# A change to a kernel

A Trainium2 kernel in raw Bass. Each change is traced through the code before it is run; then its result is given, and at the end why.

## The inputs

The reference program's inputs, by name, type and shape:

~~~text
x: float32 [512, 512]
src: int32 [16384]
dst: int32 [16384]
edge_type_4: int32 [16384]
edge_weight: float32 [16384]
L0_gnn_W: float32 [512, 512]
L0_gnn_b: float32 [512]
L0_gnn_diffusion_weights: float32 [4]
L1_gnn_W_self: float32 [512, 512]
L1_gnn_b_self: float32 [512]
L1_gnn_W_rel: float32 [4, 512, 512]
L1_gnn_b_rel: float32 [4, 512]
L1_gnn_ln1_g: float32 [512]
L1_gnn_ln1_b: float32 [512]
L1_gnn_ln2_g: float32 [512]
L1_gnn_ln2_b: float32 [512]
L1_gnn_W_ffn1: float32 [512, 1024]
L1_gnn_b_ffn1: float32 [1024]
L1_gnn_W_ffn2: float32 [1024, 512]
L1_gnn_b_ffn2: float32 [512]
L2_gnn_weight: float32 [512, 512]
L2_gnn_bias: float32 [512]
L3_gnn_Wl1: float32 [512, 512]
L3_gnn_bl1: float32 [512]
L3_gnn_Wr1: float32 [512, 512]
L3_gnn_Wl2: float32 [512, 512]
L3_gnn_bl2: float32 [512]
L3_gnn_Wr2: float32 [512, 512]
~~~

## The kernel

This version passes the check below. Parts that the changes do not touch are left out, as marked.

~~~python
from contextlib import ExitStack
import concourse.bass as bass
from concourse import mybir
F32 = mybir.dt.float32
F32R = mybir.dt.float32r
BF16 = mybir.dt.bfloat16
F16 = mybir.dt.float16
I32 = mybir.dt.int32
ALU = mybir.AluOpType
ACT = mybir.ActivationFunctionType
AX = mybir.AxisListType
PE, DVE = mybir.EngineType.PE, mybir.EngineType.DVE
P = 128
N = 512
D = 512
E = 16384
R = 4
NT = N // P
KT = D // P
CH = E // P
V = 3
WIDE = 8
DB = 16
NB = N // DB
# ... lines 25 to 31 stand in the diff
F1 = 2 * D
GT = F1 // P
EPS = 1e-5
HOPS = 3
assert N == D and E % P == 0 and CH == P and NT * R * WIDE == P and NT * OUT_R * COLS <= 512
def gnn_program(nc, x_in, src_in, dst_in, typ_in, wgt_in, w0_in, b0_in, dw_in, wself_in, bself_in, wrel_in, brel_in,
                g1_in, be1_in, g2_in, be2_in, wf1_in, bf1_in, wf2_in, bf2_in, w2_in, b2_in,
                wl1_in, bl1_in, wr1_in, wl2_in, bl2_in, wr2_in, out):
    with ExitStack() as keep:
        def sem(name):
            return keep.enter_context(nc.semaphore(name))
        def sb(name, shape, dt):
            return keep.enter_context(nc.sbuf_tensor(name, shape, dt))
        wall = sb("wall", [P, OUT_R, NT, N], F32)
        x = sb("x", [P, NT, D], F32)
        ident = sb("ident", [P, P], F32)
        ones = sb("ones", [P, P], F32)
        banks = keep.enter_context(nc.psum_tensor("bank", [P, 8, 512], F32))
        psum = [banks[:, i, :] for i in range(8)]
        eye = sb("eye", [P, 2 * N - P], BF16)
        eps = sb("eps", [P, 1], F32)
        slow_flag = sb("slow_flag", [P, 1], I32)
        def load_flag(engine, kind):
# ... lines 55 to 104 stand in the diff
        const_set, ident_ready, const_ready = sem("const_set"), sem("ident_ready"), sem("const_ready")
        eye_set, iota_ready = sem("eye_set"), sem("iota_ready")
        keys_ready, keys_t_ready, keys_out = sem("keys_ready"), sem("keys_t_ready"), sem("keys_out")
# ... lines 108 to 139 stand in the diff
            pool.wait_ge(const_set, 1)
            pool.affine_select(out=ident[:], in_=ident[:], compare_op=ALU.not_equal, fill=1.0, base=0,
                               pattern=[[-1, P]], channel_multiplier=1).then_inc(ident_ready, 1)
            pool.iota(due[:], pattern=[[0, 1]], base=0, channel_multiplier=PACE,
# ... lines 144 to 153 stand in the diff
                               pattern=[[-1, 2 * N - P]], channel_multiplier=1).then_inc(eye_set, 1)
        @block.scalar
        def _(act):
            act.dma_start(e_int[:, 1, :], src_in.rearrange(chunked, e=P)).then_inc(src_loaded, 16)
            act.dma_start(e_int[:, 2, :], typ_in.rearrange(chunked, e=P)).then_inc(typ_loaded, 16)
# ... lines 159 to 172 stand in the diff
                act.wait_ge(shift_ready, t + 1)
                act.activation(h[:, t, :], x[:, t, :], ACT.Relu, bias=shift[:, t:t + 1], scale=rstd[:, t:t + 1])\
                    .then_inc(h_ready, 1)
# ... lines 176 to 190 stand in the diff
            def link(*steps):
                for ins in steps:
                    links[0] += 1
                    ins.then_inc(chain_sem, 1)
                dve.wait_ge(chain_sem, links[0])
# ... lines 196 to 209 left out
            link(dve.tensor_scalar(bank_of, base, 7 * DB, 5, ALU.bitwise_and, ALU.logical_shift_left),
                 dve.tensor_scalar(col_of, base, DB - 2, None, ALU.bitwise_and),
# ... lines 212 to 223 stand in the diff
                 dve.tensor_tensor(check[:, 2:3], base, due[:], ALU.subtract))
            link(dve.tensor_scalar(check[:, 3:4], check[:, 0:1], float(WIDE - 1), None, ALU.is_gt),
# ... lines 226 to 253 left out
            def hots(g):
# ... lines 255 to 263 left out
                for v in range(V):
                    by = chunks(parts[:, v, :], g).unsqueeze(2).broadcast_to([P, G // 2, P, 2])
# ... lines 266 to 276 stand in the diff
                    hots(g)
# ... lines 278 to 280 left out
                    elif g == 1:
# ... lines 282 to 289 stand in the diff
                moments(3)
                scale_and_shift(3)
# ... lines 292 to 310 stand in the diff
                                              slow_key_t[:, bass.ds(c, 1)], slow_parts[:, v, bass.ds(c, 1)],
                                              ALU.is_equal, ALU.mult).then_inc(slow_ready, 1)
# ... lines 313 to 315 left out
                    for t in range(NT):
                        dve.tensor_copy(wall[:, bass.ds(r, 1), t, :].squeeze(1), psum[t]).then_inc(slow_out, 1)
# ... lines 318 to 323 stand in the diff
            pe.wait_ge(keys_ready, 3)
            for i in range(3):
# ... lines 326 to 332 stand in the diff
            pe.matmul(plan_bank[:, 2 * P:2 * P + 1], ones[:], check[:, 5:6], start=True, stop=False)
            pe.matmul(plan_bank[:, 2 * P:2 * P + 1], ones[:], check[:, 6:7], start=False, stop=True).then_inc(plan_t_ready, 1)
# ... lines 335 to 361 left out
            def chunk(c, at):
                s, a, j = c // G % RING, c % G // 2, c % 2
                place = flat[:, bass.ds(at, NT * OUT_R * COLS)].rearrange("p (h r d) -> p h r d", h=NT, r=OUT_R)
                for v in range(V):
                    pe.matmul(place[:, :, 0:R, 0:WIDE], wgt_hot[:, s, v, a, :, j], key_hot[:, s, a, :, j],
# ... lines 367 to 379 stand in the diff
                for g in range(CH // G):
# ... lines 381 to 383 left out
                    for c in range(g * G, (g + 1) * G):
                        for b in range(NB):
                            if opens(b) == c:
                                zero(b)
# ... lines 388 to 395 stand in the diff
                pe.wait_ge(slow_in, 2)
                for i in range(2):
# ... lines 398 to 407 stand in the diff
                            for v in range(V):
                                pe.matmul(psum[t], slow_src[:, t * P:(t + 1) * P], slow_key[:, v, :], start=False, stop=False)
                            ins = pe.matmul(psum[NT + t], slow_src[:, t * P:(t + 1) * P], slow_key[:, V, :],
# ... lines 411 to 442 stand in the diff
        w2 = place(0)
        sage_raw = [place(1), place(2), place(3), place(4)]
        agg_t = [place(6), place(7)]
# ... lines 446 to 459 stand in the diff
        bf1 = sb("bf1", [P, GT], F32)
        dw = sb("dw", [P, HOPS + 1], F32)
# ... lines 462 to 470 left out
        deg_root = sb("deg_root", [P, NT], F32)
# ... lines 472 to 486 stand in the diff
        NORMS = 5
        var_ready = [sem(f"var_ready{n}") for n in range(NORMS)]
        std_ready = [sem(f"std_ready{n}") for n in range(NORMS)]
# ... lines 490 to 500 stand in the diff
        sup_ready, sup_out, sup_hi, gcn_ready, gcn_out = (
# ... lines 502 to 505 left out
        split_hi, split_ready = [sem(f"split_hi{i}") for i in range(2)], [sem(f"split_ready{i}") for i in range(2)]
# ... lines 507 to 533 stand in the diff
            sp.dma_start(wf2, tiled(wf2_in)).then_inc(wf2_loaded, 16)
            sp.wait_ge(agg_ready, NT)
            sp.dma_start(sage_raw[0], tiled(wl1_in)).then_inc(sage_loaded[0], 16)
# ... lines 537 to 542 left out
            for m in range(NT):
                sp.wait_ge(sage_out[1], m + 1)
                sp.dma_start(out[m * P:(m + 1) * P, :], x[:, m, :]).then_inc(out_stored, 16)
# ... lines 546 to 570 stand in the diff
            for t in range(NT):
                pool.wait_ge(t_ready, use_of(H_FFN, t) + 1)
# ... lines 573 to 585 left out
        def _(act):
# ... lines 587 to 593 left out
            def empty(use, to):
                act.wait_ge(t_ready, use + 1)
                act.activation(to, t_bank[use % 2][:].rearrange("p (a n) -> p a n", n=to.shape[-1]) if len(to.shape) == 3
                               else t_bank[use % 2][:], ACT.Copy).then_inc(t_out, 1)
            def empty_h(what, t):
# ... lines 599 to 606 stand in the diff
                    act.wait_ge(hop_ready, (i - 1) * NT + m + 1)
                    act.activation(hi[i % 2][:, m, :], hop_bank[i][m][:], ACT.Copy, scale=inv_row[:, m:m + 1])\
# ... lines 609 to 667 left out
        def _(dve):
            links = [0]
            def link(ins):
                links[0] += 1
                ins.then_inc(chain_sem, 1)
                dve.wait_ge(chain_sem, links[0])
# ... lines 674 to 683 left out
            def affine_norm(n, t, rows, gain, plus, to):
                inverse_std(n, t)
                link(dve.scalar_tensor_tensor(rows, rows, mean_var[:, t, 0:1], gain, ALU.subtract, ALU.mult))
# ... lines 687 to 707 stand in the diff
                    if i < HOPS:
                        dve.wait_ge(hi_ready, i * NT + m + 1)
# ... lines 710 to 713 left out
                    dve.wait_ge(acc_ready, (i - 1) * NT + m + 1)
                    dve.scalar_tensor_tensor(h[:, m, :], rows[:], dw_inv[:, i - 1, m:m + 1], h[:, m, :], ALU.mult, ALU.add)\
# ... lines 716 to 728 stand in the diff
                dve.tensor_tensor(h[:, m, :], main[m][:], h[:, m, :], ALU.add).then_inc(self_out, 1)
# ... lines 730 to 733 left out
            dve.wait_ge(rel_rows_loaded, 16 * R)
            for r in range(R):
# ... lines 736 to 742 stand in the diff
            dve.wait_ge(wgt_deg_out, 1)
# ... lines 744 to 805 left out
        def _(pe):
# ... lines 807 to 821 left out
            def product(bank, pairs, start=True, stop=True):
                for i, (left, right) in enumerate(pairs):
                    ins = pe.matmul(bank, left, right, start=start and i == 0, stop=stop and i == len(pairs) - 1)
                return ins
            def tile(t):
                return slice(t * P, (t + 1) * P)
            def rows_by(weight, m):
                return [(h_t[:, k, tile(m)], weight[:, k, :]) for k in range(KT)]
            def transpose_counts(tiles):
                for t in tiles:
                    if t >= 2:
                        pe.wait_ge(adj_ready, NT + t - 1)
                    bank = misc_bank if t % 2 else cnt_bank
# ... lines 835 to 841 stand in the diff
                    ins = product(hop_bank[i][m][:], [(adj[:, s, tile(m)], part[src][:, s, :]) for part in (hi, lo)],
# ... lines 843 to 847 left out
                for s in range(NT):
                    if i == 1:
                        pe.wait_ge(adj_ready, s + 1)
# ... lines 851 to 872 stand in the diff
                    fill_h(H_REL, m + 1, h_ready[TO_REL])
                product(main[m][:], pairs[KT // 2:], start=False).then_inc(self_ready, 1)
            for r in range(R):
                pe.wait_ge(wrel_loaded[r], 16)
                for m in range(NT):
                    if r == 0:
                        pe.wait_ge(self_out, m + 1)
# ... lines 880 to 885 stand in the diff
                        if m == 0:
                            pe.wait_ge(msg_out, max(r * NT + s, (R - 1) * NT) + 1)
# ... lines 888 to 963 left out
            for layer in range(2):
# ... lines 965 to 982 left out
                        fill_h(what, m + 2, ready)
# ... lines 984 to 990 stand in the diff
# ... lines 991 to 1024 left out
~~~

## The check

Each version is built for the chip and then run in the instruction-level simulator with its race detector on. The run must end, and the outputs must be finite and agree with the reference within bounds. A version can fail by a data race, a semaphore race, a deadlock, NaN or inf, wrong values, a read of memory that it has not written, or a refusal by the build. The simulator fills memory that was never written with NaN and refuses most reads of bytes that still belong to an earlier tile.

## Change 1, to the kernel above

~~~diff
--- before.py
+++ after.py
@@ -25,7 +25,7 @@
 TAIL = DB - 2 + WIDE - DB
 COLS = DB + TAIL
 PACE = N // CH
-EARLY, LATE = 25, 28
+EARLY, LATE = 13, 28
 G = 16
 RING = 3
 OUT_R = R + 1
@@ -55,50 +55,73 @@
             return engine.to_reg(nc.values_load_multi_w_load_instructions(
                 slow_flag[0:1, 0:1], [kind], min_val=0, max_val=1,
                 skip_runtime_bounds_check_because="the chip writes 0 or 1")[1][0])
-        build_matrices(nc, sem, wall, x, ident, ones, eye, eps, slow_flag, load_flag, banks, psum, x_in, src_in, dst_in, typ_in,
-                       wgt_in, w0_in, b0_in)
-        run_blocks(nc, sem, wall, x, ident, ones, eye, eps, load_flag, psum, x_in, dw_in, wself_in, bself_in, wrel_in, brel_in,
+        slots = sb("slots", [P, 8, KT * D], F32)
+        h = sb("h", [P, NT, D], F32)
+        h_t = sb("h_t", [P, KT, N], F32)
+        adj = sb("adj", [P, NT, N], F32R)
+        cnt_r = sb("cnt_r", [P, NT, N], F32R)
+        both_ways = sb("both_ways", [P, 2, N], F32)
+        bias = sb("bias", [P, 6 + R, D], F32)
+        inv_cnt = sb("inv_cnt", [P, N], F32)
+        hi, lo = [sb("hi0", [P, NT, D], F32R), None], [sb("lo0", [P, NT, D], F32R), None]
+        ident_r = sb("ident_r", [P, P], F32R)
+        half_built, built, early_kept, late_kept = sem("half_built"), sem("built"), sem("early_kept"), sem("late_kept")
+        proj_out, hi_ready, lo_ready, sym_ready = sem("proj_out"), sem("hi_ready"), sem("lo_ready"), sem("sym_ready")
+        block = keep.enter_context(nc.Block())
+        build_matrices(nc, sem, sb, block, wall, x, ident, ones, eye, eps, slow_flag, load_flag, banks, psum, slots, h, h_t,
+                       both_ways, bias, inv_cnt, hi[0], lo[0], ident_r, cnt_r, half_built, built, early_kept, late_kept,
+                       proj_out, hi_ready, lo_ready, sym_ready, x_in, src_in, dst_in, typ_in, wgt_in, w0_in, b0_in)
+        run_blocks(nc, sem, block, wall, x, ident, ones, eye, eps, load_flag, psum, slots, h, h_t, adj, cnt_r, both_ways, bias,
+                   inv_cnt, hi, lo, built, proj_out, hi_ready, lo_ready, sym_ready,
+                   dw_in, wself_in, bself_in, wrel_in, brel_in,
                    g1_in, be1_in, g2_in, be2_in, wf1_in, bf1_in, wf2_in, bf2_in, w2_in, b2_in,
                    wl1_in, bl1_in, wr1_in, wl2_in, bl2_in, wr2_in, out)
-def build_matrices(nc, sem, wall, x, ident, ones, eye, eps, slow_flag, load_flag, banks, psum, x_in, src_in, dst_in, typ_in,
-                   wgt_in, w0_in, b0_in):
-    with ExitStack() as ctx:
-        def sb(name, shape, dt):
-            return ctx.enter_context(nc.sbuf_tensor(name, shape, dt))
-        e_int = sb("e_int", [P, 3, P], I32)
-        e_wgt = sb("e_wgt", [P, P], F32)
-        e_f32 = sb("e_f32", [P, 4, P], F32)
-        high_i = sb("high_i", [P, P], I32)
+def build_matrices(nc, sem, sb, block, wall, x, ident, ones, eye, eps, slow_flag, load_flag, banks, psum, slots, h, h_t,
+                   both_ways, bias, inv_cnt, hi0, lo0, ident_r, cnt_r, half_built, built, early_kept, late_kept,
+                   proj_out, hi_ready, lo_ready, sym_ready, x_in, src_in, dst_in, typ_in, wgt_in, w0_in, b0_in):
+    def carver(home, flat):
+        taken = [0]
+        def carve(dt, *shape):
+            size = 1
+            for n in shape:
+                size *= n
+            words = size if dt in (F32, I32) else size // 2
+            ap = flat[:, taken[0]:taken[0] + words]
+            taken[0] += words
+            assert taken[0] <= home, (taken[0], home)
+            if dt is not F32:
+                ap = ap.bitcast(dt)
+            names = " ".join(f"a{i}" for i in range(len(shape)))
+            return ap.rearrange(f"p ({names}) -> p {names}", **{f"a{i}": n for i, n in enumerate(shape)}) if len(shape) > 1 else ap
+        return carve
+    if True:
+        off_f = sb("off_f", [P, 1], F32)
+        check = sb("check", [P, 7], F32)
         base_i = sb("base_i", [P, 3], I32)
-        check = sb("check", [P, 7], F32)
-        off_f = sb("off_f", [P, 1], F32)
-        off_row = sb("off_row", [P, CH], I32)
         due = sb("due", [P, 1], F32)
-        iota_i = sb("iota_i", [P, N], I32)
-        pair_iota = sb("pair_iota", [P, P, 2], F16)
-        zeros = sb("zeros", [P, N], BF16)
-        keys_t = sb("keys_t", [P, 3, CH], F16)
-        parts = sb("parts", [P, V, CH], BF16)
-        rest = sb("rest", [P, 2, CH], F32)
-        lo_hot = sb("lo_hot", [P, RING, G // 2, P, 2], BF16)
-        key_hot = sb("key_hot", [P, RING, G // 2, P, 2], BF16)
-        cnt_hot = sb("cnt_hot", [P, RING, G // 2, NT * WIDE, 2], BF16)
-        wgt_hot = sb("wgt_hot", [P, RING, V, G // 2, P, 2], BF16)
-        tails = sb("tails", [P, OUT_R, NT, NB, TAIL], F32)
-        h = sb("h0", [P, NT, D], F32)
-        h_t = sb("h0_t", [P, KT, N], F32)
-        w0 = sb("w0", [P, KT, D], F32)
-        b0 = sb("b0", [1, D], F32)
+        b0 = wall[0:1, R, NT - 1, :]
         stats = sb("stats0", [P, NT, 6], F32)
         mean_var = sb("mean_var0", [P, NT, 2], F32)
         std, rstd, shift = (sb(f"{n}0", [P, NT], F32) for n in ("std", "rstd", "shift"))
         eps_root = sb("eps_root", [P, 1], F32)
-        slow_src = sb("slow_src", [P, N], BF16)
-        slow_key = sb("slow_key", [P, 1 + V, N], BF16)
-        slow_iota = sb("slow_iota", [P, R, N], F16)
-        slow_src_t = sb("slow_src_t", [P, CH], F32)
-        slow_key_t = sb("slow_key_t", [P, CH], F32)
-        slow_parts = sb("slow_parts", [P, V, CH], F32)
+        in_bias = carver(10 * D, bias[:].rearrange("p a n -> p (a n)"))
+        tails = in_bias(F32, OUT_R, NT, NB, TAIL)
+        w0 = bias[:, 0:KT, :]
+        e_int = in_bias(I32, 3, P)
+        e_wgt = in_bias(F32, P)
+        in_both = carver(2 * N, both_ways[:].rearrange("p a n -> p (a n)"))
+        iota_i, zeros = in_both(I32, N), in_both(BF16, N)
+        off_row, pair_iota = in_both(I32, CH), in_both(F16, P, 2)
+        in_inv = carver(N, inv_cnt[:])
+        keys_t, parts, high_i = in_inv(F16, 3, CH), in_inv(BF16, V, CH), in_inv(I32, P)
+        e_f32 = in_bias(F32, 4, P)
+        in_slots = carver(8 * KT * D, slots[:].rearrange("p a n -> p (a n)"))
+        lo_hot, key_hot = in_slots(BF16, RING, G // 2, P, 2), in_slots(BF16, RING, G // 2, P, 2)
+        cnt_hot, wgt_hot = in_slots(BF16, RING, G // 2, NT * WIDE, 2), in_slots(BF16, RING, V, G // 2, P, 2)
+        rest = in_slots(F32, 2, CH)
+        in_slow = carver(8 * KT * D, slots[:].rearrange("p a n -> p (a n)"))
+        slow_src, slow_key, slow_iota = in_slow(BF16, N), in_slow(BF16, 1 + V, N), in_slow(F16, R, N)
+        slow_src_t, slow_key_t, slow_parts = in_slow(F32, CH), in_slow(F32, CH), in_slow(F32, V, CH)
         dst_loaded, src_loaded, typ_loaded, wgt_loaded = (sem(f"{n}_loaded") for n in ("dst", "src", "typ", "wgt"))
         x_loaded = [sem(f"x{t}_loaded") for t in range(NT)]
         w0_loaded, b0_loaded = sem("w0_loaded"), sem("b0_loaded")
@@ -108,32 +131,33 @@
         plan_in, plan_t_ready, plan_ready = sem("plan_in"), sem("plan_t_ready"), sem("plan_ready")
         parts_ready, chain_sem = sem("parts_ready"), sem("build_chain")
         var_ready, std_ready, shift_ready, h_ready = sem("var0_ready"), sem("std0_ready"), sem("shift0_ready"), sem("h0_ready")
-        t_ready, t_out, proj_ready, proj_out = sem("h0_t_ready"), sem("h0_t_out"), sem("proj_ready"), sem("proj_out")
-        counts_t_ready = sem("counts_t_ready")
+        t_ready, t_out, proj_ready = sem("h0_t_ready"), sem("h0_t_out"), sem("proj_ready")
+        ident_r_ready = sem("ident_r_ready")
         lo_set, hots_ready, chunk_done = sem("lo_set"), sem("hots_ready"), sem("chunk_done")
-        block_out, tails_added = sem("block_out"), sem("tails_added")
+        block_out = sem("block_out")
         slow_in, slow_t_ready = sem("slow_in"), sem("slow_t_ready")
         slow_free, slow_ready, slow_sum, slow_out = sem("slow_free"), sem("slow_ready"), sem("slow_sum"), sem("slow_out")
         slow_cnt, slow_cnt_out = sem("slow_cnt"), sem("slow_cnt_out")
         t_bank, keys_bank, plan_bank, proj_bank = psum[0:2], psum[2], psum[3], psum[4:8]
         flat = banks[:].rearrange("p b n -> p (b n)")
         chunked = "(c e) -> c e"
+        most = slice(0, N - P)
+        last = slice(N - P, N)
         def opens(b):
             return max(0, -((LATE - b * DB) // PACE))
         def closes(b):
             return min(CH - 1, (b * DB + DB - 1 + EARLY) // PACE)
         def block_of(b):
             return psum[b % 8][:, 0:NT * OUT_R * COLS].rearrange("p (h r d) -> p h r d", h=NT, r=OUT_R)
-        block = ctx.enter_context(nc.Block())
         @block.sync
         def _(sp):
             sp.dma_start(e_int[:, 0, :], dst_in.rearrange(chunked, e=P)).then_inc(dst_loaded, 16)
             sp.dma_start(x[:, 0, :], x_in[0:P, :]).then_inc(x_loaded[0], 16)
-            sp.dma_start(e_wgt[:], wgt_in.rearrange(chunked, e=P)).then_inc(wgt_loaded, 16)
-            sp.dma_start(w0[:], w0_in.rearrange("(k p) n -> p k n", p=P)).then_inc(w0_loaded, 16)
+            sp.dma_start(e_wgt, wgt_in.rearrange(chunked, e=P)).then_inc(wgt_loaded, 16)
+            sp.dma_start(w0, w0_in.rearrange("(k p) n -> p k n", p=P)).then_inc(w0_loaded, 16)
             for t in range(1, NT):
                 sp.dma_start(x[:, t, :], x_in[t * P:(t + 1) * P, :]).then_inc(x_loaded[t], 16)
-            sp.dma_start(b0[:], b0_in.partition_broadcast(1)).then_inc(b0_loaded, 16)
+            sp.dma_start(b0, b0_in.partition_broadcast(1)).then_inc(b0_loaded, 16)
         @block.gpsimd
         def _(pool):
             pool.memset(ident[:], 0.0).then_inc(const_set, 1)
@@ -144,10 +168,10 @@
                       allow_small_or_imprecise_dtypes=True).then_inc(const_ready, 1)
             pool.memset(eps[:], EPS).then_inc(const_ready, 1)
             pool.memset(ones[:], 1.0).then_inc(const_ready, 1)
-            pool.iota(pair_iota[:], pattern=[[1, P], [0, 2]], base=0, channel_multiplier=0,
+            pool.iota(pair_iota, pattern=[[1, P], [0, 2]], base=0, channel_multiplier=0,
                       allow_small_or_imprecise_dtypes=True).then_inc(const_ready, 1)
-            pool.memset(zeros[:], 0.0).then_inc(const_ready, 1)
-            pool.iota(iota_i[:], pattern=[[1, N]], base=0, channel_multiplier=0).then_inc(iota_ready, 1)
+            pool.memset(zeros, 0.0).then_inc(const_ready, 1)
+            pool.iota(iota_i, pattern=[[1, N]], base=0, channel_multiplier=0).then_inc(iota_ready, 1)
             pool.memset(eye[:], 0.0).then_inc(eye_set, 1)
             pool.wait_ge(eye_set, 1)
             pool.affine_select(out=eye[:], in_=eye[:], compare_op=ALU.not_equal, fill=1.0, base=N - P,
@@ -159,14 +183,15 @@
             act.wait_ge(const_ready, 2)
             act.activation(eps_root[:], eps[:], ACT.Sqrt)
             act.wait_ge(keys_t_ready, 1)
-            act.activation(keys_t[:], keys_bank[:, 0:3 * P].rearrange("p (a c) -> p a c", a=3), ACT.Copy).then_inc(keys_out, 1)
+            act.activation(keys_t, keys_bank[:, 0:3 * P].rearrange("p (a c) -> p a c", a=3), ACT.Copy).then_inc(keys_out, 1)
             def empty(t):
                 act.wait_ge(t_ready, t + 1)
                 act.activation(h_t[:, :, t * P:(t + 1) * P], t_bank[t % 2].rearrange("p (k n) -> p k n", k=KT),
                                ACT.Copy).then_inc(t_out, 1)
             def keep_projection(m):
                 act.wait_ge(proj_ready, m + 1)
-                act.activation(x[:, m, :], proj_bank[m], ACT.Copy).then_inc(proj_out, 1)
+                act.activation(hi0[:, m, :], proj_bank[m], ACT.Copy).then_inc(hi_ready, 1)
+                act.activation(h[:, m, :], proj_bank[m], ACT.Copy).then_inc(proj_out, 1)
             for t in range(NT):
                 act.wait_ge(var_ready, t + 1)
                 act.activation(std[:, t:t + 1], mean_var[:, t, 1:2], ACT.Sqrt, bias=eps[:]).then_inc(std_ready, 1)
@@ -176,15 +201,23 @@
                 empty(t)
             for m in range(NT):
                 keep_projection(m)
+            act.activation(ident_r[:], ident[:], ACT.Copy).then_inc(ident_r_ready, 1)
             act.wait_ge(plan_ready, 2)
             slow = load_flag(act, mybir.EngineType.Activation)
+            def keep_early_counts():
+                act.wait_ge(half_built, 1)
+                act.activation(cnt_r[:, :, most], wall[:, R, :, most], ACT.Copy).then_inc(early_kept, 1)
             with act.If_eq(slow, 0):
-                for b in range(NB):
+                for b in range(NB - 1):
                     act.wait_ge(chunk_done, closes(b) + 1)
                     act.activation(wall[:, :, :, b * DB:(b + 1) * DB].rearrange("p r t d -> p t r d"),
                                    block_of(b)[:, :, :, 0:DB], ACT.Copy).then_inc(block_out, 1)
                     act.activation(tails[:, :, :, b, :].rearrange("p r t d -> p t r d"),
                                    block_of(b)[:, :, :, DB:COLS], ACT.Copy).then_inc(block_out, 1)
+                    if b == NB - 4:
+                        keep_early_counts()
+            with act.If_ne(slow, 0):
+                keep_early_counts()
         @block.vector
         def _(dve):
             links = [0]
@@ -212,12 +245,12 @@
                  dve.tensor_tensor(apart, dst, base.broadcast_to([P, P]), ALU.subtract))
             dve.tensor_tensor(off_f[:], bank_of, col_of, ALU.add).then_inc(plan_in, 1)
             dve.wait_ge(src_loaded, 16)
-            link(dve.tensor_scalar(high_i[:], src, N - P, None, ALU.bitwise_and))
-            dve.tensor_tensor(lo, src, high_i[:], ALU.subtract).then_inc(keys_ready, 1)
-            dve.scalar_tensor_tensor(cnt_key, high_i[:], float(WIDE) / P, apart, ALU.mult, ALU.add).then_inc(keys_ready, 1)
+            link(dve.tensor_scalar(high_i, src, N - P, None, ALU.bitwise_and))
+            dve.tensor_tensor(lo, src, high_i, ALU.subtract).then_inc(keys_ready, 1)
+            dve.scalar_tensor_tensor(cnt_key, high_i, float(WIDE) / P, apart, ALU.mult, ALU.add).then_inc(keys_ready, 1)
             dve.wait_ge(typ_loaded, 16)
             link(dve.scalar_tensor_tensor(key, typ, float(WIDE), apart, ALU.mult, ALU.add))
-            dve.scalar_tensor_tensor(key, high_i[:], float(R * WIDE) / P, key, ALU.mult, ALU.add).then_inc(keys_ready, 1)
+            dve.scalar_tensor_tensor(key, high_i, float(R * WIDE) / P, key, ALU.mult, ALU.add).then_inc(keys_ready, 1)
             dve.wait_ge(const_ready, 1)
             link(dve.tensor_reduce(check[:, 0:1], apart, AX.X, ALU.max),
                  dve.tensor_reduce(check[:, 1:2], apart, AX.X, ALU.min),
@@ -266,11 +299,14 @@
                     dve.tensor_tensor(wgt_hot[:, s, v], lo_hot[:, s], by, ALU.mult).then_inc(hots_ready, 1)
             def add_tails(q):
                 n = min(4, NB - 1 - 4 * q)
-                dve.wait_ge(block_out, 2 * (4 * q + n + 1))
+                dve.wait_ge(block_out, 2 * min(4 * q + n + 1, NB - 1))
                 first = (4 * q + 1) * DB
                 into = wall[:, :, :, first:first + (n - 1) * DB + DB].rearrange("p r t (b d) -> p (r t) b d", d=DB)[:, :, :, 0:TAIL]
-                dve.tensor_tensor(into, into, tails[:, :, :, 4 * q:4 * q + n, :].rearrange("p r t b d -> p (r t) b d"), ALU.add)\
-                    .then_inc(tails_added, 1)
+                return dve.tensor_tensor(into, into, tails[:, :, :, 4 * q:4 * q + n, :].rearrange("p r t b d -> p (r t) b d"),
+                                         ALU.add)
+            def split_projection(m):
+                dve.wait_ge(proj_out, m + 1)
+                dve.tensor_tensor(lo0[:, m, :], h[:, m, :], hi0[:, m, :].bitcast(F32), ALU.subtract).then_inc(lo_ready, 1)
             at_branch = links[0]
             with dve.If_eq(slow, 0):
                 for g in range(CH // G):
@@ -282,8 +318,15 @@
                         scale_and_shift(3)
                     elif g >= 4:
                         add_tails(g - 4)
-                for q in range(CH // G - 4, NB // 4):
-                    add_tails(q)
+                add_tails(NB // 4 - 4)
+                add_tails(NB // 4 - 3).then_inc(half_built, 1)
+                for m in range(NT - 1):
+                    split_projection(m)
+                add_tails(NB // 4 - 2)
+                split_projection(NT - 1)
+                dve.wait_ge(chunk_done, CH)
+                link(dve.tensor_copy(wall[:, :, :, N - DB:N].rearrange("p r t d -> p t r d"), block_of(NB - 1)[:, :, :, 0:DB]))
+                add_tails(NB // 4 - 1).then_inc(built, 1)
             with dve.If_ne(slow, 0):
                 links[0] = at_branch
                 scale_and_shift(2)
@@ -292,19 +335,19 @@
                 dve.tensor_copy(e_f32[:, 0, :], src).then_inc(slow_in, 1)
                 dve.scalar_tensor_tensor(e_f32[:, 1, :], typ, float(N), dst, ALU.mult, ALU.add).then_inc(slow_in, 1)
                 dve.wait_ge(iota_ready, 1)
-                link(dve.tensor_copy(slow_iota[:, 0, :], iota_i[:]))
+                link(dve.tensor_copy(slow_iota[:, 0, :], iota_i))
                 for r in range(1, R):
                     link(dve.tensor_scalar(slow_iota[:, r, :], slow_iota[:, 0, :], float(r * N), None, ALU.add))
                 dve.wait_ge(parts_ready, 1)
-                link(dve.tensor_copy(slow_parts[:], parts[:]))
+                link(dve.tensor_copy(slow_parts, parts))
                 dve.wait_ge(slow_t_ready, 2)
-                link(dve.tensor_copy(slow_src_t[:], keys_bank[:, 0:P]))
-                link(dve.tensor_copy(slow_key_t[:], keys_bank[:, P:2 * P]))
-                dve.memset(slow_src[:], 0.0).then_inc(slow_free, 1)
+                link(dve.tensor_copy(slow_src_t, keys_bank[:, 0:P]))
+                link(dve.tensor_copy(slow_key_t, keys_bank[:, P:2 * P]))
+                dve.memset(slow_src, 0.0).then_inc(slow_free, 1)
                 with dve.Fori(0, R) as r:
                     with dve.Fori(0, CH) as c:
                         dve.wait_ge(slow_free, r * CH + c + 1)
-                        dve.tensor_scalar(slow_src[:], slow_iota[:, 0, :], slow_src_t[:, bass.ds(c, 1)], None, ALU.is_equal)\
+                        dve.tensor_scalar(slow_src, slow_iota[:, 0, :], slow_src_t[:, bass.ds(c, 1)], None, ALU.is_equal)\
                             .then_inc(slow_ready, 1)
                         for v in range(V):
                             dve.tensor_scalar(slow_key[:, v, :], slow_iota[:, bass.ds(r, 1), :].squeeze(1),
@@ -318,6 +361,13 @@
                 dve.wait_ge(slow_cnt, 1)
                 for t in range(NT):
                     dve.tensor_copy(wall[:, R, t, :], psum[NT + t]).then_inc(slow_cnt_out, 1)
+                for m in range(NT):
+                    split_projection(m)
+                dve.wait_ge(slow_cnt_out, NT)
+                dve.memset(slow_src, 0.0).then_inc(half_built, 1)
+                dve.memset(slow_src, 0.0).then_inc(built, 1)
+            dve.wait_ge(built, 1)
+            dve.tensor_copy(cnt_r[:, :, last], wall[:, R, :, last]).then_inc(late_kept, 1)
         @block.tensor
         def _(pe):
             pe.wait_ge(ident_ready, 1)
@@ -326,7 +376,7 @@
                 ins = pe.transpose(keys_bank[:, i * P:(i + 1) * P], e_f32[:, i, :], ident[:])
             ins.then_inc(keys_t_ready, 1)
             pe.wait_ge(wgt_loaded, 16)
-            pe.transpose(plan_bank[:, 0:P], e_wgt[:], ident[:]).then_inc(plan_t_ready, 1)
+            pe.transpose(plan_bank[:, 0:P], e_wgt, ident[:]).then_inc(plan_t_ready, 1)
             pe.wait_ge(plan_in, 3)
             pe.wait_ge(const_ready, 3)
             pe.transpose(plan_bank[0:1, P:2 * P], off_f[:], ident[:]).then_inc(plan_t_ready, 1)
@@ -367,13 +417,6 @@
                               start=False, stop=False, skip_group_check=True)
                 pe.matmul(place[:, :, R, 0:WIDE], lo_hot[:, s, a, :, j], cnt_hot[:, s, a, :, j],
                           start=False, stop=False, skip_group_check=True).then_inc(chunk_done, 1)
-            def transpose_counts(fast):
-                for t in range(NT):
-                    if fast:
-                        pe.wait_ge(tails_added, 2 * t + 2)
-                    for s in range(NT):
-                        ins = pe.transpose(psum[t][:, s * P:(s + 1) * P], wall[:, R, s, t * P:(t + 1) * P], ident[:])
-                ins.then_inc(counts_t_ready, 1)
             with pe.If_eq(slow, 0):
                 pe.wait_ge(keys_out, 1)
                 pe.wait_ge(parts_ready, 1)
@@ -388,8 +431,7 @@
                         if c % G == 0:
                             pe.wait_ge(hots_ready, (V + 2) * (g + 1))
                         chunk(c, at[c % G])
-                pe.wait_ge(block_out, 2 * NB)
-                transpose_counts(True)
+                pe.wait_ge(block_out, 2 * (NB - 4))
             with pe.If_ne(slow, 0):
                 pe.wait_ge(proj_out, NT)
                 pe.wait_ge(keys_out, 1)
@@ -398,10 +440,10 @@
                     pe.transpose(keys_bank[:, i * P:(i + 1) * P], e_f32[:, i, :], ident[:]).then_inc(slow_t_ready, 1)
                 pe.wait_ge(slow_free, 1)
                 for t in range(NT):
-                    pe.matmul(psum[NT + t], zeros[:, 0:P], zeros[:], start=True, stop=False)
+                    pe.matmul(psum[NT + t], zeros[:, 0:P], zeros, start=True, stop=False)
                 with pe.Fori(0, R) as r:
                     for t in range(NT):
-                        pe.matmul(psum[t], zeros[:, 0:P], zeros[:], start=True, stop=False)
+                        pe.matmul(psum[t], zeros[:, 0:P], zeros, start=True, stop=False)
                     with pe.Fori(0, CH) as c:
                         pe.wait_ge(slow_ready, (r * CH + c + 1) * (V + 2))
                         for t in range(NT):
@@ -411,32 +453,50 @@
                                             start=False, stop=False)
                         ins.then_inc(slow_free, 1)
                     for t in range(NT):
-                        ins = pe.matmul(psum[t], zeros[:, 0:P], zeros[:], start=False, stop=True)
+                        ins = pe.matmul(psum[t], zeros[:, 0:P], zeros, start=False, stop=True)
                     ins.then_inc(slow_sum, 1)
                     pe.wait_ge(slow_out, r * NT + NT)
                 for t in range(NT):
-                    ins = pe.matmul(psum[NT + t], zeros[:, 0:P], zeros[:], start=False, stop=True)
+                    ins = pe.matmul(psum[NT + t], zeros[:, 0:P], zeros, start=False, stop=True)
                 ins.then_inc(slow_cnt, 1)
                 pe.wait_ge(slow_cnt_out, NT)
-                transpose_counts(False)
+            def tile(t):
+                return slice(t * P, (t + 1) * P)
+            def add_turned(t, s, start=False):
+                return pe.matmul(psum[t][:, tile(s)], cnt_r[:, s, tile(t)], ident_r[:], start=start, stop=False,
+                                 skip_group_check=True)
+            pe.wait_ge(ident_r_ready, 1)
+            pe.wait_ge(early_kept, 1)
+            for t in range(NT - 1):
+                pe.matmul(psum[t][:, most], ident_r[:], cnt_r[:, t, most], start=True, stop=False, skip_group_check=True)
+                for s in range(NT - 1):
+                    add_turned(t, s)
+                add_turned(t, NT - 1, True)
+            pe.wait_ge(late_kept, 1)
+            for t in range(NT - 1):
+                pe.matmul(psum[t][:, last], ident_r[:], cnt_r[:, t, last], start=False, stop=True, skip_group_check=True)\
+                    .then_inc(sym_ready, 1)
+            pe.matmul(psum[NT - 1], ident_r[:], cnt_r[:, NT - 1, :], start=True, stop=False, skip_group_check=True)
+            for s in range(NT):
+                ins = add_turned(NT - 1, s)
+            ins.then_inc(sym_ready, 1)
 H_REL, H_FFN, H_GCN, H_SAGE1, H_SAGE2, WL1, WR1, WL2, WR2 = range(9)
 FILLS = ([(H_REL, t) for t in range(NT)] + [(H_FFN, t) for t in range(NT)] + [(WL1, t) for t in range(NT)]
          + [(WR1, t) for t in range(NT)] + [(WL2, 0)] + [(H_GCN, t) for t in range(NT)] + [(WL2, t) for t in range(1, NT)]
          + [(what, t) for what in (H_SAGE1, WR2, H_SAGE2) for t in range(NT)])
 def use_of(what, t):
     return FILLS.index((what, t))
-def run_blocks(nc, sem, wall, x, ident, ones, eye, eps, load_flag, psum, x_in, dw_in, wself_in, bself_in, wrel_in, brel_in,
+def run_blocks(nc, sem, block, wall, x, ident, ones, eye, eps, load_flag, psum, slots, h, h_t, adj, cnt_r, both_ways, bias,
+               inv_cnt, hi, lo, built, proj_out, hi_ready, lo_ready, sym_ready, dw_in, wself_in, bself_in, wrel_in, brel_in,
                g1_in, be1_in, g2_in, be2_in, wf1_in, bf1_in, wf2_in, bf2_in, w2_in, b2_in,
                wl1_in, bl1_in, wr1_in, wl2_in, bl2_in, wr2_in, out):
     with ExitStack() as ctx:
         def sb(name, shape, dt):
             return ctx.enter_context(nc.sbuf_tensor(name, shape, dt))
-        slots = sb("slots", [P, 8, KT * D], F32)
         def place(n, k=KT):
             return slots[:, n:n + k // KT, :].rearrange("p a (k n) -> p (a k) n", k=KT)
         wself, wrel = place(1), [place(2 + r) for r in range(R)]
         msg = [place(6), place(7), place(0), place(1)]
-        wgt_sum = place(7)
         wf1 = slots[:, 2:4, :].rearrange("p a n -> p (a n)").rearrange("p (k n) -> p k n", k=KT)
         wf2 = place(4, GT)
         hid = place(6, GT)
@@ -446,14 +506,10 @@
         def sage(q, k):
             return wall[:, q, k, :]
         count = [wall[:, R, t, :] for t in range(NT)]
-        h = sb("h", [P, NT, D], F32)
-        h_t = sb("h_t", [P, KT, N], F32)
-        adj = sb("adj", [P, NT, N], F32R)
-        hi = [sb(f"hi{i}", [P, NT, D], F32R) for i in range(2)]
-        lo = [sb(f"lo{i}", [P, NT, D], F32R) for i in range(2)]
-        cnt_r = sb("cnt_r", [P, NT, N], F32R)
-        both_ways = sb("both_ways", [P, 2, N], F32)
-        bias = sb("bias", [P, 6 + R, D], F32)
+        with ExitStack() as between:
+            wgt_sum = between.enter_context(nc.sbuf_tensor("wgt_sum", [P, NT, N], F32))
+            cnt_sum = between.enter_context(nc.sbuf_tensor("cnt_sum", [P, 2, N], F32))
+        hi[1], lo[1] = sb("hi1", [P, NT, D], F32R), sb("lo1", [P, NT, D], F32R)
         bself, g1, be1, g2, be2, bf2 = (bias[:, i, :] for i in range(6))
         brel = [bias[:, 6 + r, :] for r in range(R)]
         b2, bl1, bl2 = (bias[:, 6 + i, :] for i in range(3))
@@ -472,15 +528,13 @@
         inv_root = sb("inv_root", [P, NT], F32)
         wgt_deg = sb("wgt_deg", [P, NT], F32)
         inv_wgt = sb("inv_wgt", [P, NT], F32)
-        inv_cnt = sb("inv_cnt", [P, N], F32)
         rows_loaded, rel_rows_loaded, late_rows_loaded = sem("rows_loaded"), sem("rel_rows_loaded"), sem("late_rows_loaded")
         dw_loaded, bf1_loaded = sem("dw_loaded"), sem("bf1_loaded")
-        x_again_loaded, wself_loaded, w2_loaded = sem("x_again_loaded"), sem("wself_loaded"), sem("w2_loaded")
+        wself_loaded, w2_loaded = sem("wself_loaded"), sem("w2_loaded")
         wrel_loaded = [sem(f"wrel{r}_loaded") for r in range(R)]
         wf1_loaded, wf2_loaded = sem("wf1_loaded"), sem("wf2_loaded")
         sage_loaded = [sem(f"sage{q}_loaded") for q in range(4)]
         out_stored = sem("out_stored")
-        cnt_r_ready = sem("cnt_r_ready")
         wgt_add, self_biased, ffn_biased, ln2_biased = sem("wgt_add"), sem("self_biased"), sem("ffn_biased"), sem("ln2_biased")
         gcn_biased, sage_biased = sem("gcn_biased"), sem("sage_biased")
         TO_REL, MID, OUT_FFN, TO_GCN, TO_SAGE = range(5)
@@ -490,11 +544,11 @@
         shift_ready = [sem(f"shift_ready{n}") for n in range(NORMS)]
         h_ready = [sem(f"h_ready{n}") for n in range(NORMS)]
         t_ready, t_out = sem("t_ready"), sem("t_out")
-        cnt_ready, cnt_kept, cnt_t_ready, adj_ready = sem("cnt_ready"), sem("cnt_kept"), sem("cnt_t_ready"), sem("adj_ready")
+        cnt_add, cnt_ready, cnt_t_ready, adj_ready = sem("cnt_add"), sem("cnt_ready"), sem("cnt_t_ready"), sem("adj_ready")
         inv_row_ready, deg_ready, deg_root_ready, wgt_deg_ready, wgt_deg_out = (
             sem("inv_row_ready"), sem("deg_ready"), sem("deg_root_ready"), sem("wgt_deg_ready"), sem("wgt_deg_out"))
         inv_root_ready, inv_cnt_ready = sem("inv_root_ready"), sem("inv_cnt_ready")
-        hi_ready, lo_ready, acc_ready, hop_ready = sem("hi_ready"), sem("lo_ready"), sem("acc_ready"), sem("hop_ready")
+        acc_ready, hop_ready = sem("acc_ready"), sem("hop_ready")
         self_ready, self_out, msg_ready, msg_out, agg_ready, agg_out = (
             sem("self_ready"), sem("self_out"), sem("msg_ready"), sem("msg_out"), sem("agg_ready"), sem("agg_out"))
         up_ready, up_out, down_ready, down_out = sem("up_ready"), sem("up_out"), sem("down_ready"), sem("down_out")
@@ -507,27 +561,25 @@
         chain_sem = sem("run_chain")
         main, t_bank, cnt_bank, misc_bank = psum[0:4], psum[4:6], psum[6], psum[7]
         hop_bank = [None, psum[4:8], psum[0:4], psum[4:8]]
-        in_bank, deg_bank = psum[7], psum[3]
+        in_bank, deg_bank = psum[7], psum[6]
         sage_bank = [psum[6], psum[7], psum[2], psum[3]]
         def row(ap):
             return ap.partition_broadcast(P)
         def tiled(ap, p=P):
             return ap.rearrange("(k p) n -> p k n", p=p)
-        block = ctx.enter_context(nc.Block())
         @block.sync
         def _(sp):
             sp.dma_start(dw[:], row(dw_in)).then_inc(dw_loaded, 16)
+            sp.wait_ge(built, 1)
             sp.dma_start(wself, tiled(wself_in)).then_inc(wself_loaded, 16)
             for to, of in ((bself, bself_in), (g1, g1_in), (be1, be1_in), (g2, g2_in), (be2, be2_in), (bf2, bf2_in)):
                 sp.dma_start(to, row(of)).then_inc(rows_loaded, 16)
+            sp.dma_start(wrel[0], tiled(wrel_in[0])).then_inc(wrel_loaded[0], 16)
             for r in range(R):
                 sp.dma_start(brel[r], row(brel_in[r])).then_inc(rel_rows_loaded, 16)
             sp.dma_start(bf1[:], bf1_in.rearrange("(g p) -> p g", p=P), allow_slow_non_contiguous=True)\
                 .then_inc(bf1_loaded, 16)
-            sp.wait_ge(lo_ready, NT)
-            sp.wait_ge(acc_ready, NT)
-            sp.dma_start(x[:], tiled(x_in)).then_inc(x_again_loaded, 16)
-            for r in range(R):
+            for r in range(1, R):
                 sp.dma_start(wrel[r], tiled(wrel_in[r])).then_inc(wrel_loaded[r], 16)
             sp.wait_ge(msg_ready, R * NT)
             sp.dma_start(wf1, tiled(wf1_in)).then_inc(wf1_loaded, 16)
@@ -546,25 +598,23 @@
             sp.wait_ge(out_stored, 16 * NT)
         @block.gpsimd
         def _(pool):
-            for t in range(NT):
-                pool.wait_ge(hi_ready, t + 1)
-                pool.tensor_tensor(lo[0][:, t, :], x[:, t, :], hi[0][:, t, :].bitcast(F32), ALU.subtract)\
-                    .then_inc(lo_ready, 1)
-            pool.tensor_tensor(wgt_sum, wall[:, 0, :, :], wall[:, 1, :, :], ALU.add).then_inc(wgt_add, 1)
+            pool.wait_ge(rows_loaded, 16 * 6)
+            for t in range(NT):
+                pool.wait_ge(t_ready, use_of(H_REL, t) + 1)
+                pool.tensor_tensor(h[:, t, :], h[:, t, :], bself, ALU.add).then_inc(self_biased, 1)
+                pool.wait_ge(h_ready[TO_REL], t + 1)
+                pool.tensor_tensor(x[:, t, :], x[:, t, :], be2, ALU.add).then_inc(ln2_biased, 1)
+            pool.tensor_tensor(cnt_sum[:], wall[:, R, 0:2, :], wall[:, R, 2:4, :], ALU.add).then_inc(cnt_add, 1)
+            pool.wait_ge(cnt_add, 1)
+            pool.tensor_tensor(cnt_sum[:, 0, :], cnt_sum[:, 0, :], cnt_sum[:, 1, :], ALU.add).then_inc(cnt_add, 1)
+            pool.tensor_tensor(wgt_sum[:], wall[:, 0, :, :], wall[:, 1, :, :], ALU.add).then_inc(wgt_add, 1)
             for r in range(2, R):
                 pool.wait_ge(wgt_add, r - 1)
-                pool.tensor_tensor(wgt_sum, wgt_sum, wall[:, r, :, :], ALU.add).then_inc(wgt_add, 1)
+                pool.tensor_tensor(wgt_sum[:], wgt_sum[:], wall[:, r, :, :], ALU.add).then_inc(wgt_add, 1)
             pool.wait_ge(wgt_add, R - 1)
             pool.tensor_tensor(wgt_sum[:, 0:2, :], wgt_sum[:, 0:2, :], wgt_sum[:, 2:4, :], ALU.add).then_inc(wgt_add, 1)
             pool.wait_ge(wgt_add, R)
             pool.tensor_tensor(wgt_sum[:, 0, :], wgt_sum[:, 0, :], wgt_sum[:, 1, :], ALU.add).then_inc(wgt_add, 1)
-            pool.tensor_copy(cnt_r[:], wall[:, R, :, :]).then_inc(cnt_r_ready, 1)
-            pool.wait_ge(rows_loaded, 16 * 6)
-            for t in range(NT):
-                pool.wait_ge(t_ready, use_of(H_REL, t) + 1)
-                pool.tensor_tensor(h[:, t, :], h[:, t, :], bself, ALU.add).then_inc(self_biased, 1)
-                pool.wait_ge(h_ready[TO_REL], t + 1)
-                pool.tensor_tensor(x[:, t, :], x[:, t, :], be2, ALU.add).then_inc(ln2_biased, 1)
             pool.wait_ge(msg_out, R * NT)
             for to, of in ((b2, b2_in), (bl1, bl1_in), (bl2, bl2_in)):
                 pool.dma_start(to, row(of)).then_inc(late_rows_loaded, 16)
@@ -599,8 +649,6 @@
                 empty(use_of(what, t), h_t[:, :, t * P:(t + 1) * P])
             def empty_sage(what, q, k):
                 empty(use_of(what, k), sage(q, k))
-            for m in range(NT):
-                act.activation(hi[0][:, m, :], x[:, m, :], ACT.Copy).then_inc(hi_ready, 1)
             act.wait_ge(inv_row_ready, 1)
             for i in range(1, HOPS):
                 for m in range(NT):
@@ -687,21 +735,26 @@
                 return dve.scalar_tensor_tensor(to, rows, rstd[:, t:t + 1], plus, ALU.mult, ALU.add)
             def eye_of(t):
                 return eye[:, N - P - t * P:2 * N - P - t * P]
-            for t in range(NT):
-                link(dve.tensor_tensor(both_ways[:, t % 2, :], psum[t][:], count[t], ALU.add))
-                dve.scalar_tensor_tensor(adj[:, t, :], both_ways[:, t % 2, :], 0.0, eye_of(t), ALU.is_gt, ALU.add,
+            def symmetric(t):
+                dve.wait_ge(sym_ready, t + 1)
+                dve.scalar_tensor_tensor(adj[:, t, :], psum[t], 0.0, eye_of(t), ALU.is_gt, ALU.add,
                                          accum_out=row_sum[:, t:t + 1]).then_inc(adj_ready, 1)
+            def weigh_projection(m):
+                dve.tensor_scalar(h[:, m, :], h[:, m, :], dw[:, 0:1], None, ALU.mult).then_inc(acc_ready, 1)
+            dve.wait_ge(dw_loaded, 16)
+            dve.wait_ge(proj_out, NT)
+            for m in range(2):
+                weigh_projection(m)
+            for t in range(NT):
+                symmetric(t)
             dve.wait_ge(adj_ready, NT)
             link(dve.tensor_scalar(inv_row[:], row_sum[:], 1.0, None, ALU.max))
             dve.reciprocal(inv_row[:], inv_row[:]).then_inc(inv_row_ready, 1)
-            dve.wait_ge(cnt_ready, 1)
-            dve.tensor_scalar(inv_cnt[:], in_bank[:], 1.0, None, ALU.max).then_inc(cnt_kept, 1)
-            dve.wait_ge(dw_loaded, 16)
+            for m in range(2, NT):
+                weigh_projection(m)
             dve.wait_ge(inv_row_ready, 1)
             for i in range(HOPS):
                 link(dve.tensor_scalar(dw_inv[:, i, :], inv_row[:], dw[:, i + 1:i + 2], None, ALU.mult))
-            for m in range(NT):
-                dve.tensor_scalar(h[:, m, :], x[:, m, :], dw[:, 0:1], None, ALU.mult).then_inc(acc_ready, 1)
             for i in range(1, HOPS + 1):
                 for m in range(NT):
                     rows = hop_bank[i][m]
@@ -716,13 +769,9 @@
                         .then_inc(acc_ready, 1)
                     if i == HOPS:
                         dve.wait_ge(acc_ready, i * NT + m + 1)
-                        dve.wait_ge(x_again_loaded, 16)
                         link(dve.scalar_tensor_tensor(x[:, m, :], h[:, m, :], 0.0, x[:, m, :], ALU.max, ALU.add))
                         moments(TO_REL, m, x[:, m, :])
                         scale_and_shift(TO_REL, m)
-            dve.wait_ge(wgt_deg_ready, 1)
-            link(dve.tensor_scalar(wgt_deg[:], deg_bank[:, 0:NT], 1.0, None, ALU.max))
-            dve.reciprocal(inv_wgt[:], wgt_deg[:]).then_inc(wgt_deg_out, 1)
             for m in range(NT):
                 dve.wait_ge(self_ready, m + 1)
                 dve.wait_ge(self_biased, m + 1)
@@ -736,7 +785,11 @@
                 for m in range(NT):
                     dve.wait_ge(msg_ready, r * NT + m + 1)
                     dve.tensor_tensor(msg[r][:, m, :], main[m][:], brel[r], ALU.add).then_inc(msg_out, 1)
-            dve.wait_ge(cnt_kept, 1)
+            dve.wait_ge(wgt_deg_ready, 1)
+            link(dve.tensor_scalar(wgt_deg[:], deg_bank[:, 0:NT], 1.0, None, ALU.max))
+            dve.reciprocal(inv_wgt[:], wgt_deg[:]).then_inc(wgt_deg_out, 1)
+            dve.wait_ge(cnt_ready, 1)
+            link(dve.tensor_scalar(inv_cnt[:], in_bank[:], 1.0, None, ALU.max))
             dve.reciprocal(inv_cnt[:], inv_cnt[:]).then_inc(inv_cnt_ready, 1)
             dve.wait_ge(deg_root_ready, 1)
             dve.reciprocal(inv_root[:], deg_root[:]).then_inc(inv_root_ready, 1)
@@ -835,7 +888,6 @@
                     for s in range(NT):
                         ins = pe.transpose(bank[:, tile(s)], count[s][:, tile(t)], ident[:])
                     ins.then_inc(cnt_t_ready, 1)
-            product(in_bank[:], [(ones[:], count[s]) for s in range(NT)]).then_inc(cnt_ready, 1)
             for i in range(1, HOPS + 1):
                 src = (i - 1) % 2
                 def hop(m, s):
@@ -851,22 +903,13 @@
                     pe.wait_ge(lo_ready, (i - 1) * NT + s + 1)
                     for m in range(2):
                         hop(m, s)
-                if i == 1:
-                    pe.wait_ge(cnt_kept, 1)
                 for m in range(2, NT):
                     for s in range(NT):
                         hop(m, s)
             fill_h(H_REL, 0, h_ready[TO_REL])
-            pe.wait_ge(wgt_add, R + 1)
-            pe.wait_ge(acc_ready, HOPS * NT)
-            for m in range(NT):
-                ins = product(deg_bank[:, m:m + 1], [(wgt_sum[:, 0, tile(m)], ones[:, 0:1])])
-            ins.then_inc(wgt_deg_ready, 1)
             pe.wait_ge(wself_loaded, 16)
             for m in range(NT):
                 transposed(H_REL, m)
-                if m == NT - 1:
-                    pe.wait_ge(wgt_deg_out, 1)
                 pairs = rows_by(wself, m)
                 product(main[m][:], pairs[:KT // 2], stop=False)
                 if m + 1 < NT:
@@ -880,6 +923,12 @@
                     else:
                         pe.wait_ge(msg_out, (r - 1) * NT + m + 1)
                     product(main[m][:], rows_by(wrel[r], m)).then_inc(msg_ready, 1)
+            pe.wait_ge(cnt_add, 2)
+            product(in_bank[:], [(ones[:], cnt_sum[:, 0, :])]).then_inc(cnt_ready, 1)
+            pe.wait_ge(wgt_add, R + 1)
+            for m in range(NT):
+                ins = product(deg_bank[:, m:m + 1], [(wgt_sum[:, 0, tile(m)], ones[:, 0:1])])
+            ins.then_inc(wgt_deg_ready, 1)
             for m in range(NT):
                 for r in range(R):
                     for s in range(NT):
@@ -984,7 +1033,7 @@
                 pe.wait_ge(split_ready[layer], NT)
                 if layer == 0:
                     pe.wait_ge(gcn_out, NT)
-                    pe.wait_ge(cnt_r_ready, 1)
+                    pe.wait_ge(inv_cnt_ready, 1)
                 else:
                     pe.wait_ge(sage_out[0], NT)
                 with pe.If_eq(slow, 0):
~~~

### Trace

1. Hunks in order.
 - `EARLY` goes 25 → 13.
 - One `nc.Block()` now serves both functions. `slots`, `h`, `h_t`, `cnt_r`, `both_ways`, `bias`, `inv_cnt`, `hi0`, `lo0` are allocated up front, and the build buffers are carved out of them.
 - ACT copies the projection to `hi0` and `h`, makes `ident_r` and copies early counts. DVE does block 31, the low split and late counts.
 - PE forms the symmetric sum with F32R matmuls in banks 0-3.
 - `wgt_sum` and `cnt_sum` alias `hi1`/`lo1`.
 - `deg_bank` moves to bank 6; the degree products move after the messages.
 - The second load of x is gone; the SP loads wait on `built`.

2. Carving sizes, in words.
 - TAIL = 16-2+8-16 = 6, so `tails` = 5·4·32·6 = 3840. Adding 384 + 128 + 512 gives 4864 of 5120.
 - `both_ways`: 512+256+128+128 = 1024 of 1024. `inv_cnt`: 192+192+128 = 512 of 512.
 - `slots`: 3072+3072+768+9216+256 = 16384 of 16384. No assert fires.

3. Space in bytes.
 - wall 40960, x 8192, ident and ones 1024, eye 1792, eps and flag 8, slots 65536, h/h_t/adj/cnt_r 32768, both_ways 4096, bias 20480, inv_cnt 2048, hi0/lo0 16384, ident_r 512: 193800.
 - `hi1`/`lo1` make 210184, and the build's small tensors about 228 more.
 - The Trainium skill gives about 208 KiB usable, 212992. About 2.5 KB is left for run's small tensors, some declared in unseen lines. The old run phase held the same large buffers, so growth is about 740 bytes plus padding.

4. Does `w0` (bias words 0-2047) collide with `tails` (0-3839)? ACT writes `tails` only after `keep_projection(3)`, which waits `proj_ready` 4, so PE has read `w0`. In the fast branch `b0` in `wall[0:1, R, NT - 1, :]` is overwritten by ACT after the same wait, and in its last 16 columns by DVE after `chunk_done` 128. Overwriting `h` with the projection follows `empty(3)`, hence the last transpose of the old `h`. All closed.

5. Fast loop, ACT against DVE.
 - closes(0)=7, closes(16)=71, closes(28)=min(127,476//4=119)=119, closes(30)=127.
 - Block 8 opens at chunk 25, after block 0 closes at 7. A smaller `EARLY` only closes blocks sooner; the comparison of `base` with `due` lies in unseen lines, and data outside the window takes the slow branch.
 - In the loop, g=4 needs `block_out` 10 (blocks 0-4, closes(4)=23) and g=7 needs 34 (closes(16)=71). Both lie in groups already supplied.
 - At b=28 ACT has issued 58 increments and waits `half_built`, which follows `add_tails(5)` needing 2·25=50. No cycle.
 - `add_tails(6)` needs 58, already issued. `add_tails(7)` needs min(64,62)=62, and ACT makes 31·2=62. `tails` block 31 is neither written nor read, since n=3 at q=7.

6. Is the early copy complete? `most` is columns 0-383, blocks 0-23. `add_tails(5)` covers the leading columns of blocks 21-24, so all those tails are in. `add_tails(6)` then touches blocks 25-28, disjoint from ACT's read. The late copy waits `built`; block 31's copy is linked before `add_tails(7)` adds over 29-31.

7. Bank conflict while blocks drain? PE waits `block_out` 56 and then `early_kept`, so blocks 0-28 are emptied. It writes banks 0-2, which held blocks 24-26. ACT still reads banks 5 and 6 (blocks 29, 30) and DVE bank 7 (block 31). Bank 3 is written only after `late_kept`. Hop 1 in banks 4-7 first waits `adj_ready` 1, which follows `built`. Disjoint.

8. The written bits. For t=0: the start matmul sets columns 0-383, three turned tiles add, then `add_turned(t, NT - 1, True)` clears the whole bank's bits. By the Trainium skill's PSUM page, start clears bits, not data. Columns 0-383 receive no further write. Columns 384-511 now have their bit set, so the late matmul adds. t=3 starts over 512 columns and adds four tiles from `last`. Each result is count plus transposed count, and `is_gt` 0 follows as before. `cnt_r` and `ident_r` are both F32R; both are written by ACT, and `cnt_r` partly by DVE, before PE's waits.

9. DMA into reused memory. `sp.wait_ge(built, 1)` precedes `wself`, the bias rows and `wrel`. In the fast branch DVE waits `chunk_done` 128 before `built`, so PE has left the hot tables in `slots`; every `add_tails` is earlier on DVE's FIFO. In the slow branch the memsets follow `slow_cnt`. `dw` has its own memory.

10. `hi`, `lo`, accumulation. ACT's `hi0` copy precedes the `h` copy that raises `proj_out`; DVE subtracts after `proj_out` m+1. `weigh_projection` rescales `h` later on the same DVE queue, behind DVE's own wait for `built`, so the split sees the unscaled value. `lo_ready` reaches 4 in either branch. x stays the raw input, so the residual needs no reload.

11. Aliases `wgt_sum`/`hi1`, `cnt_sum`/`lo1`. Pool writes them after `h_ready[TO_REL]` 4, past hop 3; of the hops only hop 2 has PE read index 1, and DVE's `lo1` work is earlier. `wgt_add` runs 1..5 = R+1, `cnt_add` reaches 2. Pool's read of `wall` follows `rows_loaded`, hence `built`.

12. Removed waits. `cnt_kept` guarded bank 7 before hop 1; the product now runs after the messages, when DVE has finished with hop 3's banks. Dropping `acc_ready` 12 before the self products: `h_ready[TO_REL]` 1 already lies after DVE's hop 2 reads of banks 0-3. DVE reads banks 6 and 7 right after the messages and before its aggregation work; the next users of those banks sit in unseen lines. `cnt_r_ready` is replaced, and PE itself waited early and late.

13. Forecast: no printed line yields a failure. The riskiest new access is PE writing banks 0-2 while blocks 29-31 drain, closed by `pe.wait_ge(early_kept, 1)` after `2 * (NB - 4)`. Residual risk: unseen lines, one Block carrying two bodies per engine, and tensors used after their scope. The forecast is a pass.

Verdict before the run: it passes the check (chance of passing: 77 in 100).

### Result

The version failed with a data race.

~~~text
RaceCondition: Single-core race (core 0)
READ(eye) without proper synchronization with prior op WRITE(eye) which is Pool instruction #15, but this READ is only synchronized with Pool instructions through #12.
Prior Instruction I-75 :  PL TensorScalarAffineSelect out=[dt.bfloat16@eye_set:[[896, 128], [1, 896]]] in=[R[Pool_val_1065353216_76], dt.bfloat16@eye_set:[[896, 128], [1, 896]]] base=384 pattern=[[-1, 896]] channel_multiplier=1 compare_op=AluOpType.not_equal fill_value=nan  update:S[eye_set]++1
Current Instruction I-3160 : DVE TensorScalarPtr wait:S[sym_ready]>=1 out=[dt.float32r@adj_set:[[2048, 128], [1, 512]], dt.float32@row_sum_set:[[4, 128], [1, 1]]] in=[dt.float32@bank_set:[[4096, 128], [1, 512]], 0, dt.bfloat16@eye_set+384:[[896, 128], [1, 512]]] op0=AluOpType.is_gt reverse0=False op1=AluOpType.add reverse1=False apply_transpose=False is_tensor_scalar_addr=False is_scalar_tensor_tensor=True is_tensor_tensor_scan=False negate_second_output=False  update:S[adj_ready]++1
~~~

## Trying a fix

DVE I-3160 is the first read of `eye`, in `symmetric(0)`. Pool I-75 is the `affine_select` that writes `eye` and raises `eye_set` to 2. Pool itself waits only for count 1, its memset. DVE's wait for `sym_ready` gives order through Pool #12, short of #15. No printed wait outside Pool names `eye_set`. The old code opened a second `nc.Block()` for the run, so build's end likely ordered `eye`; the one shared Block removes that boundary. The repair needs a DVE wait for `eye_set` 2 on both branches. `eye_set` is local to `build_matrices`, so build's DVE tail is the place. `iota_i` too is awaited by its own semaphore only in the slow branch though `both_ways` now holds it; Pool issues that write before `eye`'s, so this wait covers it.

~~~diff
--- before.py
+++ after.py
@@ -367,4 +367,5 @@
                 dve.memset(slow_src, 0.0).then_inc(half_built, 1)
                 dve.memset(slow_src, 0.0).then_inc(built, 1)
+            dve.wait_ge(eye_set, 2)
             dve.wait_ge(built, 1)
             dve.tensor_copy(cnt_r[:, :, last], wall[:, R, :, last]).then_inc(late_kept, 1)
~~~

The memset and the `affine_select` each add one to `eye_set`, so 2 is reached without anything from DVE, and no cycle arises. Every `symmetric` call follows the wait on DVE, on both branches. No memory or semaphore is added. The remaining risk is a second order that the old block boundary supplied, or a reuse of banks 6 and 7 in left-out lines before DVE reads the degree sums. The printed hand-overs checked are closed, so a pass is likelier than not. Chance of passing: 77 in 100.

The patched version passed the check.

The run confirms that the one wait cures the reported race in the simulator. Its output does not say which branch was taken, but the wait stands after both branches and so orders the read on either. The patched version was not run on a chip. The change stays whole. That "`sym_ready` gives order through Pool #12" overreads the message, which credits no semaphore. Whether `iota_i` needed this wait was not checked: the later use of `both_ways` lies in left-out lines, and no run tested it alone.

## Why change 1 failed

The deciding rule, from the Trainium skill's overview, is that engines run in parallel and synchronize only through semaphores. Before the change, the boundary between the two blocks likely protected the read.

On a chip nothing orders the pair either, but the select comes early and the read after all chunks, so harm there is unsettled and not run.

The trace in hindsight. Step 1 recorded that one `nc.Block()` now serves both functions, and no later step asked what the removed boundary had ordered for the constants; steps 7, 9 and 11 checked only reused banks, reused memory and `wall`. Step 13 mentions "one Block carrying two bodies per engine" only as residual risk.

Step 8 followed the symmetric sum as far as `is_gt` and left out the other operand of that instruction, `eye_of(t)`.

Running through Pool's constants in order would have shown that the last printed `const_ready` increment, on `zeros`, precedes the `eye` select, so a wait on it proves nothing about `eye`.

The recounted figures of steps 2, 3 and 5 agree with the code. The conclusion drawn in step 13, that no printed line yields a failure, was false. Step 1's "the SP loads wait on `built`" is too wide, since the load of `dw` stands before that wait; step 9 allows for it, and it played no part in the failure.

To carry over. When two blocks are merged into one, list every buffer that both bodies touch and at least one of them writes, constants included. For each, find a semaphore wait, direct or through a chain, an explicit drain or a barrier that orders the second body's access after the conflicting accesses of the first. An earlier increment on the same queue does not cover a later instruction.
